# Contraction-row handling of the matmuls in the interaction-layer accumulation on the tensor engine

A Trainium2 kernel in raw Bass, reviewed for correctness before it was run.

## The reference

~~~python
import numpy as np
import jax
import jax.numpy as jnp
def _softmax(x, axis=-1):
    return jax.nn.softmax(x, axis=axis)
def _gelu(x):
    return jax.nn.gelu(x, approximate=True)
def _silu(x):
    return jax.nn.silu(x)
def _sigmoid(x):
    return jax.nn.sigmoid(x)
def _layernorm(x, axis=-1, eps=1e-05):
    m = jnp.mean(x, axis=axis, keepdims=True)
    v = jnp.var(x, axis=axis, keepdims=True)
    return (x - m) / jnp.sqrt(v + eps)
def _scatter_add(tgt, idx, src, axis=0):
    return tgt.at[idx].add(src)
def _segment_sum(src, seg, n):
    return jax.ops.segment_sum(src, seg, n)
kernel_name = 'mk_dlrm_tower_d1_rec_r8_8037b9'
def setup_inputs(seed: int=0):
    np.random.seed(seed)
    _w = jnp.asarray
    def _rec_inputs():
        import jax
        import jax.numpy as jnp
        _tk = jax.random.key(seed)
        dense_ctx = jax.random.normal(jax.random.fold_in(_tk, 190), (512, 16), jnp.float32)
        ids = jnp.stack([jax.random.randint(jax.random.fold_in(_tk, 200 + f), (512,), 0, v, jnp.int32) for f, v in enumerate([12500, 1000, 1250, 1250, 12500, 1000, 12500, 1250, 125000, 1250, 1250, 12500, 1250, 12500, 1250, 125000, 125000, 125000, 1250, 12500, 12500, 12500, 125000, 12500, 1000, 12500, 1250, 1000, 12500, 1250, 1250, 12500, 1250, 12500, 125000, 1000, 1250, 12500, 1250, 1250])], axis=1)
        tbl_0 = 0.05 * jax.random.normal(jax.random.fold_in(_tk, 500 + 0), (12500, 32), jnp.float32)
        tbl_1 = 0.05 * jax.random.normal(jax.random.fold_in(_tk, 500 + 1), (1000, 32), jnp.float32)
        tbl_2 = 0.05 * jax.random.normal(jax.random.fold_in(_tk, 500 + 2), (1250, 32), jnp.float32)
        tbl_3 = 0.05 * jax.random.normal(jax.random.fold_in(_tk, 500 + 3), (1250, 32), jnp.float32)
        tbl_4 = 0.05 * jax.random.normal(jax.random.fold_in(_tk, 500 + 4), (12500, 32), jnp.float32)
        tbl_5 = 0.05 * jax.random.normal(jax.random.fold_in(_tk, 500 + 5), (1000, 32), jnp.float32)
        tbl_6 = 0.05 * jax.random.normal(jax.random.fold_in(_tk, 500 + 6), (12500, 32), jnp.float32)
        tbl_7 = 0.05 * jax.random.normal(jax.random.fold_in(_tk, 500 + 7), (1250, 32), jnp.float32)
        tbl_8 = 0.05 * jax.random.normal(jax.random.fold_in(_tk, 500 + 8), (125000, 32), jnp.float32)
        tbl_9 = 0.05 * jax.random.normal(jax.random.fold_in(_tk, 500 + 9), (1250, 32), jnp.float32)
        tbl_10 = 0.05 * jax.random.normal(jax.random.fold_in(_tk, 500 + 10), (1250, 32), jnp.float32)
        tbl_11 = 0.05 * jax.random.normal(jax.random.fold_in(_tk, 500 + 11), (12500, 32), jnp.float32)
        tbl_12 = 0.05 * jax.random.normal(jax.random.fold_in(_tk, 500 + 12), (1250, 32), jnp.float32)
        tbl_13 = 0.05 * jax.random.normal(jax.random.fold_in(_tk, 500 + 13), (12500, 32), jnp.float32)
        tbl_14 = 0.05 * jax.random.normal(jax.random.fold_in(_tk, 500 + 14), (1250, 32), jnp.float32)
        tbl_15 = 0.05 * jax.random.normal(jax.random.fold_in(_tk, 500 + 15), (125000, 32), jnp.float32)
        tbl_16 = 0.05 * jax.random.normal(jax.random.fold_in(_tk, 500 + 16), (125000, 32), jnp.float32)
        tbl_17 = 0.05 * jax.random.normal(jax.random.fold_in(_tk, 500 + 17), (125000, 32), jnp.float32)
        tbl_18 = 0.05 * jax.random.normal(jax.random.fold_in(_tk, 500 + 18), (1250, 32), jnp.float32)
        tbl_19 = 0.05 * jax.random.normal(jax.random.fold_in(_tk, 500 + 19), (12500, 32), jnp.float32)
        tbl_20 = 0.05 * jax.random.normal(jax.random.fold_in(_tk, 500 + 20), (12500, 32), jnp.float32)
        tbl_21 = 0.05 * jax.random.normal(jax.random.fold_in(_tk, 500 + 21), (12500, 32), jnp.float32)
        tbl_22 = 0.05 * jax.random.normal(jax.random.fold_in(_tk, 500 + 22), (125000, 32), jnp.float32)
        tbl_23 = 0.05 * jax.random.normal(jax.random.fold_in(_tk, 500 + 23), (12500, 32), jnp.float32)
        tbl_24 = 0.05 * jax.random.normal(jax.random.fold_in(_tk, 500 + 24), (1000, 32), jnp.float32)
        tbl_25 = 0.05 * jax.random.normal(jax.random.fold_in(_tk, 500 + 25), (12500, 32), jnp.float32)
        tbl_26 = 0.05 * jax.random.normal(jax.random.fold_in(_tk, 500 + 26), (1250, 32), jnp.float32)
        tbl_27 = 0.05 * jax.random.normal(jax.random.fold_in(_tk, 500 + 27), (1000, 32), jnp.float32)
        tbl_28 = 0.05 * jax.random.normal(jax.random.fold_in(_tk, 500 + 28), (12500, 32), jnp.float32)
        tbl_29 = 0.05 * jax.random.normal(jax.random.fold_in(_tk, 500 + 29), (1250, 32), jnp.float32)
        tbl_30 = 0.05 * jax.random.normal(jax.random.fold_in(_tk, 500 + 30), (1250, 32), jnp.float32)
        tbl_31 = 0.05 * jax.random.normal(jax.random.fold_in(_tk, 500 + 31), (12500, 32), jnp.float32)
        tbl_32 = 0.05 * jax.random.normal(jax.random.fold_in(_tk, 500 + 32), (1250, 32), jnp.float32)
        tbl_33 = 0.05 * jax.random.normal(jax.random.fold_in(_tk, 500 + 33), (12500, 32), jnp.float32)
        tbl_34 = 0.05 * jax.random.normal(jax.random.fold_in(_tk, 500 + 34), (125000, 32), jnp.float32)
        tbl_35 = 0.05 * jax.random.normal(jax.random.fold_in(_tk, 500 + 35), (1000, 32), jnp.float32)
        tbl_36 = 0.05 * jax.random.normal(jax.random.fold_in(_tk, 500 + 36), (1250, 32), jnp.float32)
        tbl_37 = 0.05 * jax.random.normal(jax.random.fold_in(_tk, 500 + 37), (12500, 32), jnp.float32)
        tbl_38 = 0.05 * jax.random.normal(jax.random.fold_in(_tk, 500 + 38), (1250, 32), jnp.float32)
        tbl_39 = 0.05 * jax.random.normal(jax.random.fold_in(_tk, 500 + 39), (1250, 32), jnp.float32)
        _rk = jax.random.fold_in(_tk, 7)
        W_top1 = 0.049029 * jax.random.normal(jax.random.fold_in(_tk, 801), (416, 512), jnp.float32)
        W_top2 = 0.0441942 * jax.random.normal(jax.random.fold_in(_tk, 802), (512, 256), jnp.float32)
        W_top3 = 0.0625 * jax.random.normal(jax.random.fold_in(_tk, 803), (256, 1), jnp.float32)
        b_top1 = jnp.zeros((512,), jnp.float32)
        b_top2 = jnp.zeros((256,), jnp.float32)
        return (dense_ctx, ids, tbl_0, tbl_1, tbl_2, tbl_3, tbl_4, tbl_5, tbl_6, tbl_7, tbl_8, tbl_9, tbl_10, tbl_11, tbl_12, tbl_13, tbl_14, tbl_15, tbl_16, tbl_17, tbl_18, tbl_19, tbl_20, tbl_21, tbl_22, tbl_23, tbl_24, tbl_25, tbl_26, tbl_27, tbl_28, tbl_29, tbl_30, tbl_31, tbl_32, tbl_33, tbl_34, tbl_35, tbl_36, tbl_37, tbl_38, tbl_39, W_top1, b_top1, W_top2, b_top2, W_top3)
    dense_ctx, ids, tbl_0, tbl_1, tbl_2, tbl_3, tbl_4, tbl_5, tbl_6, tbl_7, tbl_8, tbl_9, tbl_10, tbl_11, tbl_12, tbl_13, tbl_14, tbl_15, tbl_16, tbl_17, tbl_18, tbl_19, tbl_20, tbl_21, tbl_22, tbl_23, tbl_24, tbl_25, tbl_26, tbl_27, tbl_28, tbl_29, tbl_30, tbl_31, tbl_32, tbl_33, tbl_34, tbl_35, tbl_36, tbl_37, tbl_38, tbl_39, W_top1, b_top1, W_top2, b_top2, W_top3 = _rec_inputs()
    def _L0_rec_setup():
        import jax, jax.numpy as jnp
        import numpy as np
        LAYER_SIZES = [200, 200, 200]
        key = jax.random.key(seed)
        ks = jax.random.split(key, 7)
        B, F, D = (256, 40, 32)
        field_nums = [F, 100, 100]
        inp = {'inputs': jax.random.normal(ks[0], (B, F, D), dtype=jnp.float32)}
        for i, size in enumerate(LAYER_SIZES):
            fan_in = field_nums[i] * F
            inp[f'W{i}'] = jax.random.normal(ks[1 + 2 * i], (size, fan_in), dtype=jnp.float32) * (1.0 / np.sqrt(fan_in))
            inp[f'b{i}'] = jnp.zeros((size,), dtype=jnp.float32)
        return inp
    _L0_rec_all = _L0_rec_setup()
    _L0_rec_in = {k: v for k, v in _L0_rec_all.items() if k in ('W0', 'b0', 'W1', 'b1', 'W2', 'b2')}
    del _L0_rec_all
    return {'dense_ctx': dense_ctx, 'ids': ids, 'tbl_0': tbl_0, 'tbl_1': tbl_1, 'tbl_2': tbl_2, 'tbl_3': tbl_3, 'tbl_4': tbl_4, 'tbl_5': tbl_5, 'tbl_6': tbl_6, 'tbl_7': tbl_7, 'tbl_8': tbl_8, 'tbl_9': tbl_9, 'tbl_10': tbl_10, 'tbl_11': tbl_11, 'tbl_12': tbl_12, 'tbl_13': tbl_13, 'tbl_14': tbl_14, 'tbl_15': tbl_15, 'tbl_16': tbl_16, 'tbl_17': tbl_17, 'tbl_18': tbl_18, 'tbl_19': tbl_19, 'tbl_20': tbl_20, 'tbl_21': tbl_21, 'tbl_22': tbl_22, 'tbl_23': tbl_23, 'tbl_24': tbl_24, 'tbl_25': tbl_25, 'tbl_26': tbl_26, 'tbl_27': tbl_27, 'tbl_28': tbl_28, 'tbl_29': tbl_29, 'tbl_30': tbl_30, 'tbl_31': tbl_31, 'tbl_32': tbl_32, 'tbl_33': tbl_33, 'tbl_34': tbl_34, 'tbl_35': tbl_35, 'tbl_36': tbl_36, 'tbl_37': tbl_37, 'tbl_38': tbl_38, 'tbl_39': tbl_39, 'W_top1': W_top1, 'b_top1': b_top1, 'W_top2': W_top2, 'b_top2': b_top2, 'W_top3': W_top3, 'L0_rec_W0': _L0_rec_in['W0'], 'L0_rec_b0': _L0_rec_in['b0'], 'L0_rec_W1': _L0_rec_in['W1'], 'L0_rec_b1': _L0_rec_in['b1'], 'L0_rec_W2': _L0_rec_in['W2'], 'L0_rec_b2': _L0_rec_in['b2']}
def reference(dense_ctx, ids, tbl_0, tbl_1, tbl_2, tbl_3, tbl_4, tbl_5, tbl_6, tbl_7, tbl_8, tbl_9, tbl_10, tbl_11, tbl_12, tbl_13, tbl_14, tbl_15, tbl_16, tbl_17, tbl_18, tbl_19, tbl_20, tbl_21, tbl_22, tbl_23, tbl_24, tbl_25, tbl_26, tbl_27, tbl_28, tbl_29, tbl_30, tbl_31, tbl_32, tbl_33, tbl_34, tbl_35, tbl_36, tbl_37, tbl_38, tbl_39, W_top1, b_top1, W_top2, b_top2, W_top3, L0_rec_W0, L0_rec_b0, L0_rec_W1, L0_rec_b1, L0_rec_W2, L0_rec_b2):
    import jax
    import jax.numpy as jnp
    def _L0_rec_ref(inputs, W0, b0, W1, b1, W2, b2):
        import jax, jax.numpy as jnp
        import numpy as np
        LAYER_SIZES = [200, 200, 200]
        params = [(W0, b0), (W1, b1), (W2, b2)]
        B, F, D = inputs.shape
        h = inputs
        outs = []
        n_layers = len(params)
        for i, (W, bias) in enumerate(params):
            x = jnp.einsum('bhd,bmd->bhmd', h, inputs).reshape(B, -1, D)
            y = jax.nn.relu(jnp.einsum('oi,bid->bod', W, x) + bias[None, :, None])
            if i != n_layers - 1:
                h, direct = jnp.split(y, 2, axis=1)
            else:
                direct = y
            outs.append(direct)
        result = jnp.concatenate(outs, axis=1)
        return result.sum(-1)
    e = jnp.stack([tbl_0[ids[:, 0]], tbl_1[ids[:, 1]], tbl_2[ids[:, 2]], tbl_3[ids[:, 3]], tbl_4[ids[:, 4]], tbl_5[ids[:, 5]], tbl_6[ids[:, 6]], tbl_7[ids[:, 7]], tbl_8[ids[:, 8]], tbl_9[ids[:, 9]], tbl_10[ids[:, 10]], tbl_11[ids[:, 11]], tbl_12[ids[:, 12]], tbl_13[ids[:, 13]], tbl_14[ids[:, 14]], tbl_15[ids[:, 15]], tbl_16[ids[:, 16]], tbl_17[ids[:, 17]], tbl_18[ids[:, 18]], tbl_19[ids[:, 19]], tbl_20[ids[:, 20]], tbl_21[ids[:, 21]], tbl_22[ids[:, 22]], tbl_23[ids[:, 23]], tbl_24[ids[:, 24]], tbl_25[ids[:, 25]], tbl_26[ids[:, 26]], tbl_27[ids[:, 27]], tbl_28[ids[:, 28]], tbl_29[ids[:, 29]], tbl_30[ids[:, 30]], tbl_31[ids[:, 31]], tbl_32[ids[:, 32]], tbl_33[ids[:, 33]], tbl_34[ids[:, 34]], tbl_35[ids[:, 35]], tbl_36[ids[:, 36]], tbl_37[ids[:, 37]], tbl_38[ids[:, 38]], tbl_39[ids[:, 39]]], axis=1)
    z = _L0_rec_ref(e, L0_rec_W0, L0_rec_b0, L0_rec_W1, L0_rec_b1, L0_rec_W2, L0_rec_b2)
    z = z.reshape(z.shape[0], -1)
    h = jnp.concatenate([z, dense_ctx], axis=1)
    h = jnp.maximum(h @ W_top1 + b_top1, 0.0)
    h = jnp.maximum(h @ W_top2 + b_top2, 0.0)
    y = h @ W_top3
    return y
_drawn_inputs = setup_inputs
def setup_inputs(seed=0):
    import zlib
    import numpy as np
    out = dict(_drawn_inputs(seed))
    spreads = {'b_top1': (0.0, 2.0),
     'b_top2': (0.0, 2.0),
     'L0_rec_b0': (0.0, 0.302),
     'L0_rec_b1': (0.0, 0.588),
     'L0_rec_b2': (0.0, 0.8)}
    factors = {'tbl_0': 8.0,
     'tbl_1': 8.0,
     'tbl_2': 8.0,
     'tbl_3': 8.0,
     'tbl_4': 8.0,
     'tbl_5': 8.0,
     'tbl_6': 8.0,
     'tbl_7': 8.0,
     'tbl_8': 8.0,
     'tbl_9': 8.0,
     'tbl_10': 8.0,
     'tbl_11': 8.0,
     'tbl_12': 8.0,
     'tbl_13': 8.0,
     'tbl_14': 8.0,
     'tbl_15': 8.0,
     'tbl_16': 8.0,
     'tbl_17': 8.0,
     'tbl_18': 8.0,
     'tbl_19': 8.0,
     'tbl_20': 8.0,
     'tbl_21': 8.0,
     'tbl_22': 8.0,
     'tbl_23': 8.0,
     'tbl_24': 8.0,
     'tbl_25': 8.0,
     'tbl_26': 8.0,
     'tbl_27': 8.0,
     'tbl_28': 8.0,
     'tbl_29': 8.0,
     'tbl_30': 8.0,
     'tbl_31': 8.0,
     'tbl_32': 8.0,
     'tbl_33': 8.0,
     'tbl_34': 8.0,
     'tbl_35': 8.0,
     'tbl_36': 8.0,
     'tbl_37': 8.0,
     'tbl_38': 8.0,
     'tbl_39': 8.0,
     'L0_rec_W0': 8.0,
     'L0_rec_W1': 8.0,
     'L0_rec_W2': 6.346,
     'dense_ctx': 8.0}
    for name, (base, spread) in spreads.items():
        noise = np.random.default_rng([zlib.crc32(name.encode()), seed]).standard_normal(out[name].shape)
        drawn = base * np.exp(spread * noise) if base else spread * noise
        out[name] = jnp.asarray(drawn.astype(out[name].dtype))
    for name, factor in factors.items():
        out[name] = (out[name] * factor).astype(out[name].dtype)
    return out
~~~

## The kernel before

This version passed the check below.

~~~python
from collections import namedtuple
from contextlib import ExitStack
import numpy as np
import concourse.bass as bass
from concourse import mybir
F32 = mybir.dt.float32
F32R = mybir.dt.float32r
I32 = mybir.dt.int32
ALU = mybir.AluOpType
ACT = mybir.ActivationFunctionType
FIELDS = 40
DIM = 32
LAYER = 200
HALF = LAYER // 2
DENSE = 16
TOP1, TOP2 = 512, 256
COLS = 256
BLOCK = COLS // DIM
CG = COLS // 128
DUO = 2 * BLOCK
FLD_PART = 128 // DUO
FLD_DMA = FIELDS // FLD_PART
SHIFTS = 3
TILES0 = (FIELDS // 2 + 1) // SHIFTS
PAIRS0 = SHIFTS * FIELDS
REPEATED = -(-(SHIFTS * TILES0 - 1) // FLD_PART)
ROWS_X = FIELDS + REPEATED * FLD_PART
HID_IN, FLD_IN = 25, 5
HID_OUT, FLD_OUT = HALF // HID_IN, FIELDS // FLD_IN
HID_MAIN = HID_IN - 1
MAIN = HID_MAIN * FLD_IN
PAIRS = HID_IN * FLD_IN
TILES = HID_OUT * FLD_OUT
GROUP = 4
FLD_HALVES = FLD_OUT // GROUP
GROUPS = TILES // GROUP
GROUPS0 = 2
TILE_BASE = (0, TILES0, TILES0 + TILES)
ALL_TILES = TILES0 + 2 * TILES
OPERAND_ROWS = (PAIRS0 + 1, PAIRS + 1, PAIRS + 1)
PRODUCT_RING, HEADS_RING = 6, 4
RING = 12
PREP_TILES = 5
EARLY_LOADS = 4
Q_PARTS = 4
Place = namedtuple("Place", "group ring slot parity")
def cin_kernel(nc, ids, table_starts, table, w0a, w0b, w1, w2, dense_t, wt1z, wt1d, wt2, wt3, bt1, bt2,
               ident_in, sum32_in, out):
    duos = ids.shape[1]
    batch = duos * DUO
    blocks = batch // BLOCK
    assert blocks >= 6
    last_groups = GROUPS0 + 2 * GROUPS
    def place(layer, block, odd=None):
        if odd is None:
            i = block + layer
            group = slot = 0
            for k in range(i):
                for lay, n in ((0, GROUPS0), (1, GROUPS), (2, GROUPS)):
                    if 0 <= k - lay < blocks:
                        group, slot = group + n, slot + 1
            for lay, n in ((0, GROUPS0), (1, GROUPS))[:layer]:
                if 0 <= i - lay < blocks:
                    group, slot = group + n, slot + 1
            return Place(group, group % RING, slot, slot % 2)
        at = place(layer, 4 + odd)
        return Place(block * last_groups + (at.group - (4 + odd) * last_groups), at.ring,
                     block * 3 + (at.slot - (4 + odd) * 3), at.parity)
    total_groups = blocks * last_groups
    total_slots = blocks * 3
    ctx = ExitStack()
    with ctx:
        def sb(name, shape, dt=F32):
            return ctx.enter_context(nc.sbuf_tensor(name, shape, dt))
        def ps(name, shape, dt=F32):
            return ctx.enter_context(nc.psum_tensor(name, shape, dt))
        def sem(name):
            return ctx.enter_context(nc.semaphore(name))
        x_rows = nc.dram_tensor("x_rows", [duos, ROWS_X, 2 * COLS], F32, kind="Internal").ap()
        with nc.sbuf_tensor("raw_weights", [128, ALL_TILES, 2 * LAYER], F32) as raw_weights:
            pass
        weights = sb("weights", [128, ALL_TILES, 2 * LAYER], F32R)
        x_pairs = sb("x_pairs", [128, 1 + TILES0, COLS])
        x_rep = sb("x_rep", [128, 2, FLD_OUT, COLS])
        hid_rep = [sb(f"hid_rep{n}", [128, HID_OUT, COLS]) for n in (1, 2)]
        with nc.sbuf_tensor("product", [128, PRODUCT_RING, GROUP, COLS], F32) as product:
            pass
        tails = sb("tails", [128, PRODUCT_RING, GROUP, COLS], F32R)
        heads = sb("heads", [128, HEADS_RING, GROUP, COLS], F32R)
        acc_copy = sb("acc_copy", [128, CG, 2 * LAYER])
        y_relu = sb("y_relu", [128, CG, LAYER])
        hid = [sb(f"hid{n}", [HALF, COLS]) for n in (1, 2)]
        z_t = sb("z_t", [HALF, Q_PARTS, batch])
        gathered = sb("gathered", [128, 2, FLD_DMA, DIM])
        rows_all = sb("rows_all", [128, duos, FLD_DMA], I32)
        rows_now = sb("rows_now", [128, FLD_DMA], I32)
        starts_sb = sb("starts_sb", [128, FLD_DMA], I32)
        wait_taker = sb("wait_taker", [1, 3])
        ident = sb("ident", [128, 128])
        sum32 = sb("sum32", [128, 128 // DIM])
        dense_sb = sb("dense_sb", [DENSE, batch])
        wt1d_sb = sb("wt1d_sb", [DENSE, TOP1])
        wt3_sb = sb("wt3_sb", [128, TOP2 // 128])
        bt1_sb = sb("bt1_sb", [128, TOP1 // 128])
        bt2_sb = sb("bt2_sb", [128, TOP2 // 128])
        wt1z_sb = x_pairs[0:HALF, :, :].rearrange("p a c -> p (a c)").rearrange(
            "p (q n) -> p q n", q=Q_PARTS)
        wt2_sb = hid_rep[0][:, :, :]
        top1_act = product[:, :, :, :].rearrange("p a b c -> p (a b c)")[:, 0:TOP1 // 128 * batch].rearrange(
            "p (t n) -> p t n", t=TOP1 // 128)
        top2_act = hid_rep[1][:, :, :].rearrange("p a c -> p (a c)")[:, 0:TOP2 // 128 * batch].rearrange(
            "p (t n) -> p t n", t=TOP2 // 128)
        y_row = acc_copy[0:1, :, :].rearrange("p a c -> p (a c)")[:, 0:batch]
        acc = ps("acc", [128, 2, CG, 512])
        hid_ps = ps("hid_ps", [128, 2, 512])
        z_ps = ps("z_ps", [128, 2, 512])
        ids_loaded = sem("ids_loaded")
        consts_loaded = sem("consts_loaded")
        swapped_loaded = [sem(f"swapped_loaded{n}") for n in range(2)]
        prep_added = sem("prep_added")
        weight_heads = sem("weight_heads")
        weight_tails = sem("weight_tails")
        ones_set = sem("ones_set")
        rows_ready = sem("rows_ready")
        rows_copied = sem("rows_copied")
        taker_set = sem("taker_set")
        waits_taken = sem("waits_taken")
        x_gathered = sem("x_gathered")
        first_gathered = sem("first_gathered")
        x_stored = sem("x_stored")
        first_stored = [sem("first_stored0"), sem("first_stored1")]
        duos_stored = sem("duos_stored")
        pairs_loaded = sem("pairs_loaded")
        x_rep_loaded = [[sem(f"x_rep_loaded{p}{h}") for h in range(FLD_HALVES)] for p in range(2)]
        hid_loaded = [sem("hid_loaded1"), sem("hid_loaded2")]
        products_made = sem("products_made")
        heads_made = sem("heads_made")
        tails_made = sem("tails_made")
        groups_used = sem("groups_used")
        acc_copied = sem("acc_copied")
        y_summed = sem("y_summed")
        y_relued = sem("y_relued")
        y_turned = sem("y_turned")
        z_copied = sem("z_copied")
        hid_copied = [sem("hid_copied1"), sem("hid_copied2")]
        top_loaded = sem("top_loaded")
        top2_loaded = sem("top2_loaded")
        top1_done = sem("top1_done")
        top1_relued = sem("top1_relued")
        top2_done = sem("top2_done")
        top2_relued = sem("top2_relued")
        y_done = sem("y_done")
        y_copied = sem("y_copied")
        out_stored = sem("out_stored")
        PAIR_DMAS = 1 + SHIFTS
        X_REP_DMAS = 1 + GROUP
        HID_DMAS = 2 * HID_OUT
        CONSTS = 7
        GATHERS, STORES = 16 * FLD_DMA, 16 * 2
        prep = [(0, GROUP, w0a[:, 0:GROUP, :]), (GROUP, TILES0 - GROUP, w0a[:, GROUP:TILES0, :])]
        for layer, w in ((1, w1), (2, w2)):
            for t in range(0, TILES, PREP_TILES):
                k = min(PREP_TILES, TILES - t)
                prep.append((TILE_BASE[layer] + t, k, w[:, t:t + k, :]))
        split_until = [2, 2 + -(-TILES // PREP_TILES), len(prep)]
        prep_loaded = [sem(f"prep_loaded{n}") for n in range(len(prep))]
        def split_after(i, layer=None, q=None):
            w1 = list(range(split_until[0], split_until[1]))
            w2 = list(range(split_until[1], split_until[2]))
            if i == "start":
                return list(range(split_until[0]))
            if (i, layer) == (0, 0):
                return w1[:4]
            if (i, layer) == (1, 0):
                return w1[4:]
            if layer == 1 and i in (1, 2):
                n = (i - 1) * (GROUPS // 2) + q // 2
                return w2[n:n + 1]
            return []
        def raw(n):
            t, k, _ = prep[n]
            return raw_weights[0:prep_rows(t), t:t + k, LAYER:2 * LAYER]
        def swapped(n):
            t, k, _ = prep[n]
            flat = hid_rep[n][0:prep_rows(t), :, :].rearrange("p a c -> p (a c)")
            return flat[:, 0:k * LAYER].rearrange("p (t o) -> p t o", o=LAYER)
        def slots_of(i, odd):
            slots = [(layer, where(layer, i, odd), i - layer) for layer in range(3)]
            if odd is None:
                before = [(layer, where(layer, i - 1, None), i - 1 - layer) for layer in range(3)]
                before = ([x for x in before if x[1]] or [None])[-1]
            else:
                at = slots[0][1]
                before = (2, Place(at.group - GROUPS, (at.ring - GROUPS) % RING, at.slot - 1, 1 - at.parity), i - 3)
            l0, l1, l2 = (x if x[1] else None for x in slots)
            return before, l0, l1, l2
        def prep_rows(t):
            return OPERAND_ROWS[0] if t < TILES0 else OPERAND_ROWS[1]
        def above_zero(engine, semaphore, value):
            if not isinstance(value, int) or value > 0:
                engine.wait_ge(semaphore, value)
        def iterations(engine, step):
            for i in range(4):
                step(i, None)
            with engine.Fori(2, blocks // 2) as pair:
                step(pair * 2, 0)
                step(pair * 2 + 1, 1)
            step(blocks, None)
            step(blocks + 1, None)
        def where(layer, i, odd):
            if odd is None:
                return place(layer, i - layer) if 0 <= i - layer < blocks else None
            return place(layer, i - layer, (odd + layer) % 2)
        def group_tiles(layer, q):
            return TILES0 - GROUP if (layer, q) == (0, 1) else GROUP
        block = ctx.enter_context(nc.Block())
        def stored_parts(duo, buffer):
            rows = x_rows[duo, 0:ROWS_X, :].rearrange("(k f) (s d) -> (f s) k d", f=FLD_PART, d=DIM)
            return ((rows[:, 0:FLD_DMA, :], gathered[:, buffer, :, :]),
                    (rows[:, FLD_DMA:FLD_DMA + REPEATED, :], gathered[:, buffer, 0:REPEATED, :]))
        @block.sync
        def _(sp):
            def block_rows(duo, parity, first, n):
                return x_rows[parity // 2:duos, :, :][duo, first:first + n, (parity % 2) * COLS:(parity % 2 + 1) * COLS]
            def load_pairs(duo, parity):
                sp.dma_start(x_pairs[0:PAIRS0, 0, :],
                             block_rows(duo, parity, 0, FIELDS).unsqueeze(1).to_broadcast([FIELDS, SHIFTS, COLS])).then_inc(pairs_loaded, 16)
                for j in range(SHIFTS):
                    rows = block_rows(duo, parity, j, FIELDS)
                    shifted = bass.AP(tensor=rows.tensor, offset=rows.offset,
                                      ap=[[2 * COLS, FIELDS], [SHIFTS * 2 * COLS, TILES0], [1, COLS]])
                    sp.dma_start(x_pairs[j:PAIRS0:SHIFTS, 1:1 + TILES0, :], shifted).then_inc(pairs_loaded, 16)
            sp.dma_start(rows_all[:, :, :], ids).then_inc(ids_loaded, 16)
            sp.dma_start(starts_sb[:, :], table_starts).then_inc(ids_loaded, 16)
            for n in range(2):
                t, k, _ = prep[n]
                sp.dma_start(swapped(n), w0b[:, t:t + k, :]).then_inc(swapped_loaded[n], 16)
            for dst, src in ((ident[:, :], ident_in), (sum32[:, :], sum32_in), (dense_sb[:, :], dense_t),
                             (wt1d_sb[:, :], wt1d), (wt3_sb[:, :], wt3), (bt1_sb[:, :], bt1), (bt2_sb[:, :], bt2)):
                sp.dma_start(dst, src).then_inc(consts_loaded, 16)
            def load_x_rep(duo, parity, half):
                groups = slice(half * GROUP, (half + 1) * GROUP)
                for g in reversed(range(half * GROUP, (half + 1) * GROUP)):
                    fields = block_rows(duo, parity, g * FLD_IN, FLD_IN)
                    sp.dma_start(x_rep[0:MAIN, parity, g, :],
                                 fields.unsqueeze(0).to_broadcast([HID_MAIN, FLD_IN, COLS])).then_inc(x_rep_loaded[parity][half], 16)
                rows = block_rows(duo, parity, half * GROUP * FLD_IN, FIELDS // FLD_HALVES)
                by_field = bass.AP(tensor=rows.tensor, offset=rows.offset,
                                   ap=[[2 * COLS, FLD_IN], [FLD_IN * 2 * COLS, GROUP], [1, COLS]])
                sp.dma_start(x_rep[MAIN:PAIRS, parity, groups, :], by_field).then_inc(x_rep_loaded[parity][half], 16)
            def store(duo):
                for part in stored_parts(duo, duo):
                    sp.dma_start(*part).then_inc(first_stored[duo], 16)
            sp.wait_ge(first_gathered, GATHERS)
            store(0)
            sp.wait_ge(first_stored[0], STORES)
            sp.wait_ge(ones_set, 1)
            load_pairs(0, 0)
            sp.wait_ge(ones_set, 2)
            for half in range(FLD_HALVES):
                load_x_rep(0, 0, half)
            sp.wait_ge(x_gathered, GATHERS)
            store(1)
            sp.wait_ge(ones_set, 3)
            def load_hid(n):
                for g in range(HID_OUT):
                    for rows, first, maps in ((slice(0, MAIN), 0, HID_MAIN), (slice(MAIN, PAIRS), HID_MAIN, 1)):
                        at = g * HID_IN + first
                        sp.dma_start(hid_rep[n][rows, g, :],
                                     hid[n][at:at + maps, :].unsqueeze(1).to_broadcast([maps, FLD_IN, COLS])).then_inc(hid_loaded[n], 16)
            def step(i, odd, duo=None):
                l0, l1, l2 = (where(layer, i, odd) for layer in range(3))
                whole = odd is not None
                parity = odd if whole else i % 2
                duo = duo if whole else i // 2
                if whole or i + 1 < blocks:
                    if whole:
                        sp.wait_ge(hid_copied[0], i + 1)
                    else:
                        sp.wait_ge(products_made, l0.group + GROUPS0)
                    if parity and (whole or i > 2):
                        sp.wait_ge(duos_stored, duo)
                    elif parity:
                        sp.wait_ge(first_stored[1], STORES)
                    load_pairs(duo, 1 + parity)
                if not whole and 0 < i < blocks and l2 is None:
                    for half in range(FLD_HALVES):
                        load_x_rep(duo, parity, half)
                if whole or i < blocks:
                    if not whole:
                        sp.wait_ge(hid_copied[0], i + 1)
                    if l1 is not None:
                        sp.wait_ge(products_made, l1.group + GROUPS)
                    load_hid(0)
                    for half in range(FLD_HALVES) if l2 is not None else ():
                        sp.wait_ge(products_made, l2.group + (half + 1) * HID_OUT)
                        load_x_rep(duo, parity, half)
                if l1 is not None:
                    sp.wait_ge(hid_copied[1], i)
                    if l2 is not None:
                        sp.wait_ge(products_made, l2.group + GROUPS)
                    load_hid(1)
            for i in range(4):
                step(i, None)
            with sp.Fori(2, duos - 1) as duo:
                step(duo * 2, 0, duo)
                step(duo * 2 + 1, 1, duo)
            step(blocks - 2, None)
            step(blocks - 1, None)
            sp.wait_ge(products_made, place(0, blocks - 1).group + GROUPS0)
            sp.dma_start(wt1z_sb, wt1z).then_inc(top_loaded, 16)
            step(blocks, None)
            sp.wait_ge(products_made, place(1, blocks - 1).group + GROUPS)
            sp.dma_start(wt2_sb, wt2).then_inc(top2_loaded, 16)
            sp.wait_ge(y_copied, 1)
            sp.dma_start(out.rearrange("b o -> o b"), y_row).then_inc(out_stored, 16)
            sp.wait_ge(out_stored, 16)
        @block.gpsimd
        def _(pool):
            def gather(buffer, k, rows, done):
                pool.indirect_dma_start(gathered[:, buffer, k, :], None, table,
                                        bass.IndirectOffsetOnAxis(rows, 0)).then_inc(done, 16)
            def add(s):
                pool.wait_ge(acc_copied, s + 1)
                above_zero(pool, waits_taken, s)
                pool.tensor_tensor(wait_taker[:, 1:2], wait_taker[:, 0:1], wait_taker[:, 0:1], ALU.add).then_inc(waits_taken, 1)
                pool.dma_start(acc_copy[:, :, 0:LAYER], acc_copy[:, :, LAYER:2 * LAYER],
                               accum_op=ALU.add).then_inc(y_summed, 16)
            pool.memset(wait_taker[:, :], 0.0).then_inc(taker_set, 1)
            pool.wait_ge(taker_set, 1)
            pool.wait_ge(rows_ready, 1)
            for duo, gathers_done in ((0, first_gathered), (1, x_gathered)):
                for k in range(FLD_DMA):
                    gather(duo, k, rows_all[:, duo, k:k + 1], gathers_done)
            pool.wait_ge(first_stored[0], STORES)
            add(0)
            adds = 6
            assert adds > FLD_DMA
            with pool.Fori(2, duos) as duo:
                first = 1 + (duo - 2) * adds
                pool.tensor_copy(rows_now[:, :], rows_all[:, bass.ds(duo, 1), :].rearrange("p c k -> p (c k)")).then_inc(rows_copied, 1)
                pool.wait_ge(rows_copied, duo - 1)
                for k in range(FLD_DMA):
                    add(first + k)
                    gather(0, k, rows_now[:, k:k + 1], x_gathered)
                pool.wait_ge(x_gathered, duo * GATHERS)
                add(first + FLD_DMA)
                for part in stored_parts(duo, 0):
                    pool.dma_start(*part).then_inc(x_stored, 16)
                pool.wait_ge(x_stored, (duo - 1) * STORES)
                pool.tensor_tensor(wait_taker[:, 2:3], wait_taker[:, 0:1], wait_taker[:, 0:1], ALU.add).then_inc(duos_stored, 1)
                pool.wait_ge(duos_stored, duo - 1)
            done = 1 + (duos - 2) * adds
            with pool.Fori(done, total_slots) as s:
                add(s)
        @block.scalar
        def _(act):
            loads = [0]
            def load_weights(until):
                while loads[0] < min(until, len(prep)):
                    n = loads[0]
                    act.dma_start(raw(n), prep[n][2]).then_inc(prep_loaded[n], 16)
                    loads[0] += 1
            def split_heads(*chunks_now):
                for n in chunks_now:
                    t, k, _ = prep[n]
                    if n < 2:
                        act.wait_ge(prep_added, n + 1)
                    else:
                        act.wait_ge(prep_loaded[n], 16)
                    act.activation(weights[0:prep_rows(t), t:t + k, 0:LAYER], raw(n), ACT.Copy).then_inc(weight_heads, 1)
                    if n in split_after(0, 0) or n > split_until[1]:
                        load_weights(n + 1 + EARLY_LOADS)
            load_weights(EARLY_LOADS)
            split_heads(*split_after("start"))
            def make_heads(layer, at, b, q):
                g, ring = at.group + q, (at.ring + q) % RING
                tiles = group_tiles(layer, q)
                act.wait_ge(products_made, g + 1)
                above_zero(act, groups_used, g - (HEADS_RING - 1))
                rows = OPERAND_ROWS[layer]
                act.activation(heads[0:rows, ring % HEADS_RING, 0:tiles, :], product[0:rows, ring % PRODUCT_RING, 0:tiles, :],
                               ACT.Copy).then_inc(heads_made, 1)
            def copy_acc(layer, at, b):
                act.wait_ge(groups_used, at.group + (GROUPS, GROUPS0)[layer == 0])
                above_zero(act, y_relued, at.slot)
                act.activation(acc_copy[:, :, :], acc[:, at.parity, :, 0:2 * LAYER], ACT.Copy).then_inc(acc_copied, 1)
            def relu(layer, at, b):
                act.wait_ge(y_summed, (at.slot + 1) * 16)
                above_zero(act, y_turned, at.slot)
                act.activation(y_relu[:, :, :], acc_copy[:, :, 0:LAYER], ACT.Relu).then_inc(y_relued, 1)
            def copy_turned(layer, at, b):
                act.wait_ge(y_turned, at.slot + 1)
                cols = slice(b * BLOCK, (b + 1) * BLOCK) if isinstance(b, int) else bass.ds(b * BLOCK, BLOCK)
                if layer < 2:
                    above_zero(act, hid_loaded[layer], b * (16 * HID_DMAS))
                    act.activation(hid[layer][:, :], hid_ps[0:HALF, layer, 0:COLS], ACT.Copy).then_inc(hid_copied[layer], 1)
                    act.activation(z_t[:, layer, cols], z_ps[0:HALF, at.parity, 0:BLOCK], ACT.Copy).then_inc(z_copied, 1)
                else:
                    act.activation(z_t[:, 2:4, cols],
                                   z_ps[0:HALF, at.parity, 0:2 * BLOCK].rearrange("p (q b) -> p q b", q=2),
                                   ACT.Copy).then_inc(z_copied, 1)
            def heads_and_results(slot, previous):
                for q in range(4):
                    make_heads(*slot, q)
                copy_acc(*previous)
                make_heads(*slot, 4)
                make_heads(*slot, 5)
                relu(*previous)
                make_heads(*slot, 6)
                make_heads(*slot, 7)
                copy_turned(*previous)
            def step(i, odd):
                before, l0, l1, l2 = slots_of(i, odd)
                first, second = (l1, l2) if l1 else (l2, None)
                if first and not l0:
                    heads_and_results(first, before)
                    if second:
                        heads_and_results(second, first)
                    return
                if before and before[0] == 0:
                    copy_acc(*before)
                    make_heads(*l0, 0)
                    relu(*before)
                    make_heads(*l0, 1)
                    copy_turned(*before)
                    before = None
                    split_heads(*split_after(i, 0, 0))
                elif l0:
                    make_heads(*l0, 0)
                    make_heads(*l0, 1)
                    if odd is None and i == 0:
                        load_weights(split_until[0] + EARLY_LOADS)
                    split_heads(*(split_after(i, 0, 0) if odd is None else ()))
                def split_now(q):
                    return split_after(i, 1, q) if odd is None and l1 else ()
                split_heads(*split_now(0))
                for q in range(2) if first else ():
                    make_heads(*first, q)
                if odd is None and i == 1:
                    load_weights(split_until[1] + 1 + EARLY_LOADS)
                if before:
                    copy_acc(*before)
                split_heads(*split_now(2))
                for q in range(2, 4) if first else ():
                    make_heads(*first, q)
                if before:
                    relu(*before)
                if l0 and first:
                    copy_acc(*l0)
                split_heads(*split_now(4))
                for q in range(4, 6) if first else ():
                    make_heads(*first, q)
                if before:
                    copy_turned(*before)
                split_heads(*split_now(6))
                if first:
                    make_heads(*first, 6)
                if l0 and first:
                    relu(*l0)
                if first:
                    make_heads(*first, 7)
                for q in range(2) if second else ():
                    make_heads(*second, q)
                if l0 and first:
                    copy_turned(*l0)
                if second:
                    for q in range(2, 4):
                        make_heads(*second, q)
                    copy_acc(*first)
                    make_heads(*second, 4)
                    make_heads(*second, 5)
                    relu(*first)
                    make_heads(*second, 6)
                    make_heads(*second, 7)
                    copy_turned(*first)
            iterations(act, step)
            step(blocks + 2, None)
            act.wait_ge(consts_loaded, 16 * CONSTS)
            act.wait_ge(groups_used, total_groups)
            for t in range(TOP1 // 128):
                act.wait_ge(top1_done, t + 1)
                act.activation(top1_act[:, t, :], acc[:, t // CG, t % CG, 0:batch], ACT.Relu,
                               bias=bt1_sb[:, t:t + 1]).then_inc(top1_relued, 1)
            for t in range(TOP2 // 128):
                act.wait_ge(top2_done, t + 1)
                act.activation(top2_act[:, t, :], hid_ps[:, t, 0:batch], ACT.Relu,
                               bias=bt2_sb[:, t:t + 1]).then_inc(top2_relued, 1)
            act.wait_ge(y_done, 1)
            act.activation(y_row, z_ps[0:1, 0, 0:batch], ACT.Copy).then_inc(y_copied, 1)
        @block.vector
        def _(dve):
            dve.memset(x_pairs[:, :, :], 1.0).then_inc(ones_set, 1)
            dve.wait_ge(ids_loaded, 16 * 2)
            dve.tensor_tensor(rows_all[:, :, :], rows_all[:, :, :],
                              starts_sb[:, :].unsqueeze(1).to_broadcast([128, duos, FLD_DMA]), ALU.add).then_inc(rows_ready, 1)
            dve.memset(x_rep[:, :, :, :], 1.0).then_inc(ones_set, 1)
            def split_tails(*chunks_now):
                for n in chunks_now:
                    t, k, _ = prep[n]
                    dve.wait_ge(weight_heads, n + 1)
                    dve.tensor_tensor(weights[0:prep_rows(t), t:t + k, LAYER:2 * LAYER], raw(n),
                                      weights[0:prep_rows(t), t:t + k, 0:LAYER].bitcast(F32), ALU.subtract).then_inc(weight_tails, 1)
            for n in range(2):
                dve.wait_ge(prep_loaded[n], 16)
                dve.wait_ge(swapped_loaded[n], 16)
                dve.tensor_tensor(raw(n), raw(n), swapped(n), ALU.add).then_inc(prep_added, 1)
            dve.wait_ge(prep_added, 2)
            dve.memset(hid_rep[0][:, :, :], 1.0)
            dve.memset(hid_rep[1][:, :, :], 1.0).then_inc(ones_set, 1)
            split_tails(*split_after("start"))
            def make_products(layer, at, q, b, parity):
                g, place0 = at.group + q, (at.ring + q) % PRODUCT_RING
                rows = OPERAND_ROWS[layer]
                out = product[0:rows, place0:place0 + 2, :, :]
                if layer == 0:
                    dve.wait_ge(pairs_loaded, (b + 1) * (16 * PAIR_DMAS))
                    first = x_pairs[0:rows, 0, :].unsqueeze(1).to_broadcast([rows, TILES0, COLS])
                    second = x_pairs[0:rows, 1:1 + TILES0, :]
                    out = out.rearrange("p a b c -> p (a b) c")[:, 0:TILES0, :]
                else:
                    half, hid_block = q // HID_OUT, q % HID_OUT
                    if q == 0:
                        dve.wait_ge(hid_loaded[layer - 1], (b + 1) * (16 * HID_DMAS))
                    if hid_block == 0 and layer == 1:
                        if isinstance(b, int):
                            dve.wait_ge(x_rep_loaded[parity][half], (b // 2 + 1) * (16 * X_REP_DMAS))
                        else:
                            dve.wait_ge(x_rep_loaded[parity][half], (b - parity + 2) * (8 * X_REP_DMAS))
                    shape = [rows, 2, GROUP, COLS]
                    first = hid_rep[layer - 1][0:rows, hid_block:hid_block + 2, :].unsqueeze(2).to_broadcast(shape)
                    second = x_rep[0:rows, parity, half * GROUP:(half + 1) * GROUP, :].unsqueeze(1).to_broadcast(shape)
                above_zero(dve, groups_used, g - (PRODUCT_RING - 2))
                dve.tensor_tensor(out, first, second, ALU.mult).then_inc(products_made, 2)
            def make_tails(layer, q, g, ring):
                tiles, rows = group_tiles(layer, q), OPERAND_ROWS[layer]
                dve.wait_ge(heads_made, g + 1)
                dve.tensor_tensor(tails[0:rows, ring % PRODUCT_RING, 0:tiles, :],
                                  product[0:rows, ring % PRODUCT_RING, 0:tiles, :],
                                  heads[0:rows, ring % HEADS_RING, 0:tiles, :].bitcast(F32),
                                  ALU.subtract).then_inc(tails_made, 1)
            previous = [None]
            def make_previous_tails(g, ring):
                layer, q = previous[0]
                for n in (2, 1):
                    make_tails(layer, q + 2 - n, g - n, (ring - n) % RING)
                previous[0] = None
            def step(i, odd):
                for layer in range(3):
                    at = where(layer, i, odd)
                    if at is None:
                        continue
                    parity = (i - layer) % 2 if odd is None else (odd + layer) % 2
                    for q in range(0, (GROUPS, GROUPS0)[layer == 0], 2):
                        make_products(layer, at, q, i - layer, parity)
                        if previous[0]:
                            make_previous_tails(at.group + q, at.ring + q)
                        previous[0] = (layer, q)
                        if odd is None and (i == 0 or i == 1 and (layer, q) in ((0, 0), (1, 0))):
                            make_previous_tails(at.group + 2, at.ring + 2)
                        if odd is None:
                            split_tails(*split_after(i, layer, q))
            dve.wait_ge(ones_set, 3)
            iterations(dve, step)
            make_previous_tails(total_groups, total_groups)
        @block.tensor
        def _(pe):
            pe.wait_ge(consts_loaded, 16 * CONSTS)
            def accumulate(layer, at, b, q):
                g, ring = at.group + q, (at.ring + q) % RING
                rows, last_q = OPERAND_ROWS[layer], (GROUPS, GROUPS0)[layer == 0] - 1
                if q == 0 and isinstance(b, int) and b == 0:
                    pe.wait_ge(weight_tails, split_until[layer])
                if q == 0:
                    above_zero(pe, acc_copied, at.slot - 1)
                pe.wait_ge(tails_made, g + 1)
                tiles = group_tiles(layer, q)
                for k in range(tiles):
                    w = weights[0:rows, TILE_BASE[layer] + GROUP * q + k, :]
                    for c in range(CG):
                        cols = slice(c * 128, (c + 1) * 128)
                        nc.tensor.matmul(acc[:, at.parity, c, 0:2 * LAYER], heads[0:rows, ring % HEADS_RING, k, cols], w,
                                         start=(q == 0 and k == 0), stop=False)
                        last = nc.tensor.matmul(acc[:, at.parity, c, LAYER:2 * LAYER], tails[0:rows, ring % PRODUCT_RING, k, cols],
                                                w[:, 0:LAYER], start=False, stop=(q == last_q and k == tiles - 1))
                last.then_inc(groups_used, 1)
            def turn(layer, at, b):
                pe.wait_ge(y_relued, at.slot + 1)
                above_zero(pe, z_copied, at.slot - 1)
                if layer < 2:
                    above_zero(pe, hid_copied[layer], b)
                    for c in range(CG):
                        nc.tensor.transpose(hid_ps[0:HALF, layer, c * 128:(c + 1) * 128], y_relu[:, c, 0:HALF], ident[:, :])
                for n, first in enumerate((HALF,) if layer < 2 else (0, HALF)):
                    for c in range(CG):
                        at_col = n * BLOCK + c * (BLOCK // CG)
                        last = nc.tensor.matmul(z_ps[0:HALF, at.parity, at_col:at_col + BLOCK // CG],
                                                y_relu[:, c, first:first + HALF], sum32[:, :], start=True, stop=True)
                last.then_inc(y_turned, 1)
            def step(i, odd):
                before, l0, l1, l2 = slots_of(i, odd)
                first, second = (l1, l2) if l1 else (l2, None)
                if before and before[0] == 0:
                    turn(*before)
                    before = None
                if l0:
                    accumulate(*l0, 0)
                    accumulate(*l0, 1)
                if l0 and first:
                    accumulate(*first, 0)
                    accumulate(*first, 1)
                if l0 and before:
                    turn(*before)
                for q in (range(2, 5) if l0 else range(4)) if first else ():
                    accumulate(*first, q)
                if before and not l0:
                    turn(*before)
                if l0 and first:
                    turn(*l0)
                for q in range(5 if l0 else 4, GROUPS) if first else ():
                    accumulate(*first, q)
                if second:
                    for q in range(4):
                        accumulate(*second, q)
                    turn(*first)
                    for q in range(4, GROUPS):
                        accumulate(*second, q)
            iterations(pe, step)
            def top1(t, parts, end=False):
                bank, cols = acc[:, t // CG, t % CG, 0:batch], slice(t * 128, (t + 1) * 128)
                if not end:
                    nc.tensor.matmul(bank, wt1d_sb[:, cols], dense_sb[:, :], start=True, stop=False)
                for q in parts:
                    last = nc.tensor.matmul(bank, wt1z_sb[:, q, cols], z_t[:, q, :],
                                            start=False, stop=(q == Q_PARTS - 1))
                if end:
                    last.then_inc(top1_done, 1)
            last_slot = place(2, blocks - 1)
            assert last_slot.parity == 1
            pe.wait_ge(top_loaded, 16)
            pe.wait_ge(acc_copied, total_slots - 1)
            pe.wait_ge(z_copied, total_slots - 1)
            for t in range(CG):
                top1(t, (0, 1))
            turn(2, last_slot, blocks - 1)
            pe.wait_ge(acc_copied, total_slots)
            for t in range(CG, 2 * CG):
                top1(t, (0, 1))
            pe.wait_ge(z_copied, total_slots)
            for t in range(2 * CG):
                top1(t, (2, 3), end=True)
            pe.wait_ge(top2_loaded, 16)
            for k in range(TOP1 // 128):
                pe.wait_ge(top1_relued, k + 1)
                for t in range(TOP2 // 128):
                    last = nc.tensor.matmul(hid_ps[:, t, 0:batch], wt2_sb[:, k, t * 128:(t + 1) * 128], top1_act[:, k, :],
                                            start=(k == 0), stop=(k == TOP1 // 128 - 1))
                    if k == TOP1 // 128 - 1:
                        last.then_inc(top2_done, 1)
            for k in range(TOP2 // 128):
                pe.wait_ge(top2_relued, k + 1)
                last = nc.tensor.matmul(z_ps[0:1, 0, 0:batch], wt3_sb[:, k:k + 1], top2_act[:, k, :],
                                        start=(k == 0), stop=(k == TOP2 // 128 - 1))
            last.then_inc(y_done, 1)
def lay_out(inputs):
    def arr(name):
        return np.asarray(inputs[name])
    shift = np.arange(SHIFTS)[:, None, None] + SHIFTS * np.arange(TILES0)[None, None, :]
    i = np.arange(FIELDS)[None, :, None]
    i, m = np.broadcast_arrays(i, (i + shift) % FIELDS)
    w = arr("L0_rec_W0").reshape(LAYER, FIELDS, FIELDS)
    w0a = np.zeros((PAIRS0 + 1, TILES0, LAYER), w.dtype)
    w0b = np.zeros((PAIRS0 + 1, TILES0, LAYER), w.dtype)
    w0a[:PAIRS0] = w[:, i, m].transpose(2, 1, 3, 0).reshape(PAIRS0, TILES0, LAYER)
    w0a[PAIRS0, 0] = arr("L0_rec_b0")
    w0b[:PAIRS0] = w[:, m, i].transpose(2, 1, 3, 0).reshape(PAIRS0, TILES0, LAYER)
    w0b[0:PAIRS0:SHIFTS, 0] = 0
    w0b[SHIFTS - 1:PAIRS0:SHIFTS, TILES0 - 1] = 0
    batch = arr("ids").shape[0]
    ids = arr("ids").reshape(batch // DUO, DUO, FLD_DMA, FLD_PART).transpose(3, 1, 0, 2)
    packed = {"ids": np.ascontiguousarray(ids.reshape(128, batch // DUO, FLD_DMA)), "w0a": w0a, "w0b": w0b}
    for n in (1, 2):
        w = arr(f"L0_rec_W{n}").reshape(LAYER, HID_OUT, HID_IN, FLD_HALVES, GROUP, FLD_IN)
        full = np.zeros((PAIRS + 1, TILES, LAYER), w.dtype)
        full[:PAIRS] = w.transpose(2, 5, 3, 1, 4, 0).reshape(PAIRS, TILES, LAYER)
        full[PAIRS, 0] = arr(f"L0_rec_b{n}")
        packed[f"w{n}"] = full
    wt1 = arr("W_top1")
    packed["dense_t"] = np.ascontiguousarray(arr("dense_ctx").T)
    packed["wt1z"] = np.ascontiguousarray(wt1[:2 * LAYER].reshape(Q_PARTS, HALF, TOP1).transpose(1, 0, 2))
    packed["wt1d"] = np.ascontiguousarray(wt1[2 * LAYER:])
    packed["wt2"] = np.ascontiguousarray(arr("W_top2").reshape(TOP1 // 128, 128, TOP2).transpose(1, 0, 2))
    packed["wt3"] = np.ascontiguousarray(arr("W_top3").reshape(TOP2 // 128, 128).T)
    packed["bt1"] = np.ascontiguousarray(arr("b_top1").reshape(TOP1 // 128, 128).T)
    packed["bt2"] = np.ascontiguousarray(arr("b_top2").reshape(TOP2 // 128, 128).T)
    packed["ident"] = np.eye(128, dtype=np.float32)
    packed["sum32"] = np.repeat(np.eye(128 // DIM, dtype=np.float32), DIM, axis=0)
    tables = [arr(f"tbl_{f}") for f in range(FIELDS)]
    packed["table"] = np.concatenate(tables)
    starts = np.cumsum([0] + [t.shape[0] for t in tables[:-1]]).astype(np.int32)
    packed["table_starts"] = np.repeat(starts.reshape(FLD_DMA, FLD_PART).T, DUO, axis=0)
    return packed
def build(nc, packed, batch):
    def dram(name):
        a = packed[name]
        return nc.dram_tensor(f"in_{name}", a.shape, mybir.dt.from_np(a.dtype), kind="ExternalInput").ap()
    args = {name: dram(name) for name in packed}
    out = nc.dram_tensor("out_y", (batch, 1), F32, kind="ExternalOutput").ap()
    cin_kernel(nc, args["ids"], args["table_starts"], args["table"], args["w0a"], args["w0b"], args["w1"],
               args["w2"], args["dense_t"], args["wt1z"], args["wt1d"], args["wt2"], args["wt3"], args["bt1"],
               args["bt2"], args["ident"], args["sum32"], out)
def kernel(**inputs):
    import concourse.bacc as bacc
    from concourse.bass_utils import run_bass_kernel_spmd
    packed = lay_out(inputs)
    nc = bacc.Bacc("TRN2", target_bir_lowering=False, num_devices=1)
    build(nc, packed, packed["dense_t"].shape[1])
    r = run_bass_kernel_spmd(nc, [{f"in_{name}": a for name, a in packed.items()}], core_ids=[0])
    return r.results[0]["out_y"]
~~~

## The change

For the closing tile of the second interaction layer, the contraction over 126 operand rows is issued as two shorter contractions, rows 0 to 63 and rows 64 to 125. Each half multiplies its slice of `heads` and `tails` by the matching rows of `weights` and adds into the same accumulator. All other tiles keep the single full-height contraction. The sums, the accumulation flags and the one `groups_used` increment per group are meant to stay as they were.

~~~diff
--- before.py
+++ after.py
@@ -578,11 +578,14 @@
                 for k in range(tiles):
                     w = weights[0:rows, TILE_BASE[layer] + GROUP * q + k, :]
                     for c in range(CG):
                         cols = slice(c * 128, (c + 1) * 128)
-                        nc.tensor.matmul(acc[:, at.parity, c, 0:2 * LAYER], heads[0:rows, ring % HEADS_RING, k, cols], w,
+                        for r in (range(0, 128, 64) if layer == 1 and q == last_q and k == tiles - 1 else (0,)):
+                            rr = slice(r, min(rows, r + 64)) if layer == 1 and q == last_q and k == tiles - 1 else slice(0, rows)
+                            w = weights[rr, TILE_BASE[layer] + GROUP * q + k, :]
+                            nc.tensor.matmul(acc[:, at.parity, c, 0:2 * LAYER], heads[rr, ring % HEADS_RING, k, cols], w,
                                          start=(q == 0 and k == 0), stop=False)
-                        last = nc.tensor.matmul(acc[:, at.parity, c, LAYER:2 * LAYER], tails[0:rows, ring % PRODUCT_RING, k, cols],
+                            last = nc.tensor.matmul(acc[:, at.parity, c, LAYER:2 * LAYER], tails[rr, ring % PRODUCT_RING, k, cols],
                                                 w[:, 0:LAYER], start=False, stop=(q == last_q and k == tiles - 1))
                 last.then_inc(groups_used, 1)
             def turn(layer, at, b):
                 pe.wait_ge(y_relued, at.slot + 1)
~~~

## The check

The check is the build for the chip, then a run in the instruction-level simulator with its race detector on. The run must end, and the outputs must be finite and agree with the reference within bounds. The ways it can end:

A. it passes
B. a data race: two accesses to the same memory (SBUF, PSUM or DRAM) that nothing orders, a PSUM bank conflict among them
C. a semaphore race: a wait that different increments can meet, or an increment or clear that is not ordered with a wait and can change what the wait sees
D. deadlock or hang: instructions wait on each other for ever, whether the build finds the cycle, the simulator stops, or the run times out
E. NaN or inf turns up in an output or on the way
F. wrong values: finite, but they differ from the reference by more than the check allows
G. a read of memory that was never written or still holds another tile's data, or an access out of bounds
H. the build refuses the kernel: no space, an operand or instruction that the hardware rules do not allow, or a check of the builder such as low-precision accumulation
I. the chip stops the program with an error

## The review, before the run

**Scope.** The split applies when `layer == 1 and q == last_q and k == tiles - 1`, that is q = 7, k = 3, once per block and for both values of c. With 512 samples there are 64 blocks, so it runs in every one, inside the hardware loop and outside it.

**Slices.** `rows` is `OPERAND_ROWS[1]` = 126. `range(0, 128, 64)` gives r = 0 and 64, so `rr` is 0:64 and 64:126. The halves are disjoint and cover all 126 rows. `heads[rr, ...]`, `tails[rr, ...]` and `weights[rr, ...]` use the same `rr`, so no operand is mismatched. Everywhere else `rr` is 0:rows, as before. Rebinding `w` inside the loop is harmless because each trip sets it again. Both starts, 0 and 64, are legal row-tile positions.

**Unwritten reads.** `heads` and `tails` are written over 0:126 for this layer, and the weight heads and tails over the same rows. The waits on `tails_made` and `weight_tails` are unchanged.

**Semaphores.** `last` is the r = 64, c = 1 tails matmul, the final one in program order. `last.then_inc(groups_used, 1)` still fires once per group, so 64 × 18 = 1152 matches `total_groups`. Matmuls complete in order, so ACT's wait before `copy_acc` and the ring-reuse waits on `groups_used` still cover every read and write.

**Accumulation flags.** `start` is false at q = 7, so no written-bits are cleared. `stop` is now true on the r = 0 tails matmul, and two more matmuls into that bank follow. The Trainium skill's page "PSUM — Partial Sum Buffer" says the last-matmul flag acts like plain accumulation, so the values should survive. A builder or simulator that tracks open groups could object, which leaves a small risk.

**Numerics.** The only change is one or two more fp32 additions per accumulator element, far below any sensible bound.

**PSUM bank, the place of least trust.** Each `acc[:, parity, c, :]` is 512 fp32, exactly one 2 KiB bank over 128 partitions. For one c the order is now:

1. heads 0:64 → columns 0:400
2. tails 0:64 → columns 200:400
3. heads 64:126 → columns 0:400
4. tails 64:126 → columns 200:400

Before the change all contractions here had 121 or 126 rows and occupied the full array height, so consecutive matmuls shared row groups and ran one after another. Now matmuls 1 and 2 use row groups 0–1, while 3 and 4 use row groups 2–3.

The skill's page "TensorE: Matmul & The Clock Gate" describes such tiles as concurrent, with starts about 4 ns apart. A 200-column stream at 2.4 GHz lasts about 83 ns, so matmul 3 can begin while matmul 2 is still writing. Both write the same bank in all four quadrants, and columns 200:400 are the very same addresses.

The PSUM page says different row tiles may not access one bank at the same time and that software must order them. It reports a collision error at four or more fp32 columns per matmul; here there are 200 and 400. No wait stands between matmuls 2 and 3: the loop issues them back to back on PE. Issue order fixes when each starts and finishes but does not stop them overlapping.

The boundary from c = 0 to c = 1 (64:126, then 0:64) also switches row tiles, but it goes to another bank and is safe. In `top1`, the `wt1d_sb` matmul (K = 16) followed by the K = 100 `wt1z_sb` matmul shares a bank too. Those two overlap in row group 0, are not disjoint tiles, and passed before.

**Doubt.** The operands are float32r, whose weight load belongs to the matmul itself, so real overlap may be smaller than for bf16. If the race detector treats all PE work as strictly serial, it would report no race here. A builder restriction on float32r row tiles is also possible, though nothing shown states one.

A 0.18, B 0.66, C 0.01, D 0.01, E 0.01, F 0.04, G 0.01, H 0.06, I 0.02

Forecast: B

## The result

The version failed with a data race.

~~~text
PsumBankConflict: PSUM bank conflict (core 0): PE WRITE(acc) and the earlier PE WRITE(acc) both use PSUM bank 0, partitions 0-31, and nothing orders them: the earlier instruction is PE instruction #190 and engine PE is only synchronized with PE instructions through #124. PSUM collision: two Tensor Engine matmuls from different row tiles (stationary operands at SBUF partitions 0 and 64, tiling mode 64x128) write the same PSUM bank quadrant (partitions 0-127 and 0-127) without ordering. The PE array runs different row tiles of one tiling mode concurrently; on trn2 this is NRT error 1004 (PSUM_COLLISION) at 4 or more fp32 columns per matmul and silently wrong sums at 1-2 columns. Order the two with a semaphore wait, or put them on different banks. (neuron-cc's scheduler fences such pairs, in a pass concourse does not run; Tile serializes the accesses to each PSUM bank.)
Prior Instruction I-2142 :  PE Matmult out=[dt.float32@acc_set+200:[[2048, 128], [1, 200]]] in=[dt.float32r@weights_set+15200:[[28400, 64], [1, 200]], dt.float32r@tails_set+5888:[[6144, 64], [1, 128]]] start_tensor_calc=False stop_tensor_calc=True tile_size=(64, 128) tile_position=(0, 0) 
Current Instruction I-2143 :  PE Matmult out=[dt.float32@acc_set:[[2048, 128], [1, 400]]] in=[dt.float32r@weights_set+1832800:[[28400, 62], [1, 400]], dt.float32r@heads_set+265984:[[4096, 62], [1, 128]]] start_tensor_calc=False stop_tensor_calc=False tile_size=(64, 128) tile_position=(64, 0) 
~~~

## Why

**The fault.** For layer 1, `q == last_q` and `k == tiles - 1`, the loop over `r` issues the contraction as rows 0:64 and then rows 64:126. Both halves write `acc[:, at.parity, c, ...]`, which for one `c` is a single PSUM bank of 512 fp32 columns over 128 partitions. A contraction of 64 or 62 rows occupies only half the height of the array, so the halves become two row tiles. The message prints them as `tile_size=(64, 128)` at `tile_position=(0, 0)` and `(64, 0)`. Row tiles of one tiling mode run concurrently, and no wait stands between the two.

**Which matmuls they are.**
- The weight pitch is 28400 = 71 × 400. Offset 15200 / 400 = 38 = 7 + 4·7 + 3, so the tile is layer 1, q = 7, k = 3.
- The tails offset 5888 = 5·1024 + 768 is ring slot 5, k = 3, c = 0.
- The heads offset 265984 = 64·4096 + 3·1024 + 768 is partition 64, ring slot 3, k = 3, c = 0.
- Slot 5 of six and slot 3 of four give ring 11. `place(1, 0)` starts at group 4 with parity 0, so its q = 7 is group 11. Counting `place` over the other layer-1 blocks gives ring 9, 3 or 7 there, so this is block 0, the first time the split executes.

**Where #190 and #124 come from.** Counting only matmuls and transposes on PE:
1. Step 0, layer 0: 7 tiles × 4 = 28.
2. Step 1: `turn` adds 4 (32), and layer 0 of block 1 adds 28 (60).
3. Layer 1, q = 0 to 3 adds 64, reaching 124. Then q = 4 (140), the `turn` of layer 0 (144), q = 5 (160) and q = 6 (176).
4. q = 7, k = 0 to 2 adds 12 (188). Then heads 0:64 is #189 and tails 0:64 is #190. Heads 64:126 follows and is refused.

For group 11, `pe.wait_ge(tails_made, g + 1)` leads back through `heads_made` to `above_zero(act, groups_used, g - (HEADS_RING - 1))`, which is `groups_used` ≥ 8. The eighth increment is group 7's last matmul, #124. The existing semaphores therefore vouch for PE only that far; #190 lies beyond it.

**What has no part in it.** The row slices match on every operand and cover rows 0 to 125 once. Rebinding `w` is harmless. `last.then_inc(groups_used, 1)` still fires once per group. The `stop` now also set on the first half's tails matmul shows as `stop_tensor_calc=True`, but the complaint is not about it. `start` is false at q = 7.

**Repair.** No repair is shown. The smallest supported by a run removes the `r` loop and `rr` and issues rows `0:rows` at once. That is the earlier text, which passed. It cures the fault, because a 126-row contraction has no second row tile to run beside it.

For this conflict alone, a new semaphore could be raised by the first half's tails matmul and waited on by PE before the second half, for each `c` and each block (not run). Giving the halves different banks would also separate them, but the results would then have to be added afterwards, and `acc`, `hid_ps` and `z_ps` already take all eight banks, so room would have to be made first (not run). Swapping the `c` and `r` loops would not help by itself, since nothing would yet order the two writes to each bank.

**Not settled.** The run stops at the first conflict. The same pair at c = 1 in bank 1 and in later blocks follows from the same rule but is not shown. Whether anything else, such as the early `stop`, would be refused afterwards is not shown either.

## On a chip

Most likely yes, on the evidence of the Trainium skill's page "PSUM — Partial Sum Buffer": two TensorE writes from different row tiles of one tiling mode into one bank and quadrant raise `PSUM_COLLISION` (status 1004) at four or more fp32 columns, and here there are 200 and 400. The tool message states the same. Neither says how far float32r matmuls overlap, and this kernel was not run on a chip.

## The review in hindsight

The forecast was right, and so was the cause. The deciding step was to list the four matmuls for one `c` with their rows and columns, and to note that "matmuls 1 and 2 use row groups 0–1, while 3 and 4 use row groups 2–3", all in one bank. It then refused to take issue order as enough: "Issue order fixes when each starts and finishes but does not stop them overlapping." The pair it named, matmul 2 against matmul 3, is exactly the pair in the message.

It also kept apart two places that look alike but that this rule does not cover: the change from c = 0 to c = 1, which goes to another bank (the run stopped before reaching it), and the K = 16 then K = 100 pair in `top1`, which are not disjoint row tiles and which the check accepted before the change.

The probability held back for a detector that treats PE as serial was the open question, and the run answers it: such writes are not taken as ordered. The review did not work out how far the existing semaphores order PE against itself. That would have given the figure #124, but the finding does not depend on it.

## What to carry to other kernels

When a change shortens a matmul's contraction or moves its operands to another start partition, work out which row tile each matmul lands on. Two row tiles of one tiling mode that write the same PSUM bank and quadrant need a semaphore wait or an explicit drain between them, or different banks, even though both are issued by the tensor engine in program order and belong to one accumulation group. Splitting a contraction over rows can leave the arithmetic intact and still remove the ordering that full-height matmuls had.
